# A change to a kernel

A Trainium2 kernel in Tile for eight cores. Each change is traced through the code before it is run; then its result is given, and at the end why.

## The inputs

From the reference program:

~~~python
kernel_name = 'mk_adj_resnorm_d2_adj_512_8be6e3'
def setup_float32(seed: int = 0):
    np.random.seed(seed)
    _w = jnp.asarray
    def _rec_inputs():
        import jax
        import jax.numpy as jnp
        _gk = jax.random.key(0)
        x = -0.001547 + 1.001 * jax.random.normal(jax.random.fold_in(_gk, 1), (128, 128, 512), jnp.float32)
        _w = (1.0 + jnp.arange(128, dtype=jnp.float32)) ** -0.5
        _w = _w / _w.mean()
        _pij = jnp.clip(0.125 * _w[:, None] * _w[None, :], 0.0, 1.0)
        _a = jax.random.uniform(jax.random.fold_in(_gk, 2), (128, 128)) < _pij
        _a = jnp.logical_or(_a, jnp.swapaxes(_a, -1, -2))
        _a = jnp.logical_or(_a, jnp.eye(128, dtype=bool))
        _af = _a.astype(jnp.float32)
        _af = _af * jax.random.uniform(jax.random.fold_in(_gk, 3), (128, 128), jnp.float32, 0.05, 0.237401)
        adj = _af
        return x, adj
    x, adj = _rec_inputs()
    def _L0_gnn_setup():
        import jax, jax.numpy as jnp
        import numpy as np
        key = jax.random.key(0)
        k1, k2, k3, k4 = jax.random.split(key, 4)
        B, D, N = (4, 128, 512)
        scale = 1.0 / np.sqrt(2 * D)
        x = jax.random.normal(k1, (B, D, N), dtype=jnp.float32)
        W1 = jax.random.normal(k2, (D, D), dtype=jnp.float32) * scale
        W2 = jax.random.normal(k3, (D, D), dtype=jnp.float32) * scale
        b = jax.random.normal(k4, (D,), dtype=jnp.float32) * scale
        return {'x': x, 'W1': W1, 'W2': W2, 'b': b}
    _L0_gnn_all = _L0_gnn_setup()
    _L0_gnn_in = {k: v for k, v in _L0_gnn_all.items() if k in ('b', )}
    del _L0_gnn_all
    def _L1_gnn_setup():
        import jax, jax.numpy as jnp
        import numpy as np
        B, N, D, H = (16, 1025, 512, 8)
        LN_EPS = 1e-05
        def _make_mask(key, n):
            n_proto = n - 1
            adj = jax.random.bernoulli(key, 0.03, (n_proto, n_proto)).astype(jnp.float32)
            adj = jnp.clip(adj + adj.T + jnp.eye(n_proto, dtype=jnp.float32), 0.0, 1.0)
            mask = jnp.zeros((n, n), dtype=jnp.float32)
            mask = mask.at[0, :].set(1.0).at[:, 0].set(1.0)
            mask = mask.at[1:, 1:].set(adj)
            return mask
        key = jax.random.key(0)
        ks = jax.random.split(key, 7)
        s = 1.0 / np.sqrt(D)
        return {'x': jax.random.normal(ks[0], (B, N, D), dtype=jnp.float32), 'w_qkv': jax.random.uniform(ks[1], (D, 3 * D), dtype=jnp.float32, minval=-s, maxval=s), 'w_proj': jax.random.uniform(ks[2], (D, D), dtype=jnp.float32, minval=-s, maxval=s), 'b_proj': jnp.zeros((D,), dtype=jnp.float32), 'ln_gamma': jnp.ones((D,), dtype=jnp.float32), 'ln_beta': jnp.zeros((D,), dtype=jnp.float32), 'attn_mask': _make_mask(ks[3], N)}
    _L1_gnn_all = _L1_gnn_setup()
    _L1_gnn_in = {k: v for k, v in _L1_gnn_all.items() if k in ('w_qkv', 'w_proj', 'b_proj', 'ln_gamma', 'ln_beta', )}
    del _L1_gnn_all
    return {
        "x": x,
        "adj": adj,
        "L0_gnn_b": _L0_gnn_in["b"],
        "L1_gnn_w_qkv": _L1_gnn_in["w_qkv"],
        "L1_gnn_w_proj": _L1_gnn_in["w_proj"],
        "L1_gnn_b_proj": _L1_gnn_in["b_proj"],
        "L1_gnn_ln_gamma": _L1_gnn_in["ln_gamma"],
        "L1_gnn_ln_beta": _L1_gnn_in["ln_beta"],
    }
def setup_inputs():
    return {k: jnp.asarray(v).astype(jnp.bfloat16) for k, v in setup_float32(0).items()}
~~~

## The kernel

This version passes the check below.

~~~python
import concourse.bass as bass
import concourse.tile as tile
from concourse import mybir
from concourse.libnrt import PhysicalAddress, fabric_of
from concourse.masks import make_identity
N_CORES = 8
NODE = 128
BPC = 16
NP = BPC // 2
CHUNKS = [2] * 7 + [1, 1]
T = 128
D = 512
H = 8
HD = 64
EPS = 1e-5
NEG = -1e30
BF = mybir.dt.bfloat16
F32 = mybir.dt.float32
ACTF = mybir.ActivationFunctionType
ALU = mybir.AluOpType
AX = mybir.AxisListType
ENG = mybir.EngineType
def input_shard_spec():
    return {"x": (("core_a", "core_b", "hbm"), None, None)}
def kernel(tc, ins, outs):
    nc = tc.nc
    x = ins["x"]
    adj = ins["adj"]
    w_qkv = ins["L1_gnn_w_qkv"]
    w_proj = ins["L1_gnn_w_proj"]
    b_proj = ins["L1_gnn_b_proj"]
    gamma = ins["L1_gnn_ln_gamma"]
    beta = ins["L1_gnn_ln_beta"]
    out = outs[0]
    out_v = out.rearrange("(r b) n d -> n r b d", r=N_CORES)
    x_v = x.rearrange("b n d -> n b d")
    fabric = fabric_of("TRN2")
    phys_of = {PhysicalAddress.from_phys(k).to_logical(): k for k in range(NODE)}
    from contextlib import ExitStack
    with ExitStack() as es:
        pool = lambda name, bufs, **kw: es.enter_context(tc.tile_pool(name=name, bufs=bufs, **kw))
        const = pool("const", 1)
        keep = pool("keep", 1)
        work = pool("work", 2)
        small = pool("small", 4)
        PS = bass.MemoryType.PSUM
        ps_t = pool("ps_t", 2, space=PS)
        ps_mm = pool("ps_mm", 2, space=PS)
        ps_s = pool("ps_s", 2, space=PS)
        ps_o = pool("ps_o", 1, space=PS)
        land = const.tile([128, N_CORES - 1, BPC, D], BF, name="land")
        nc.scalar.preload_act_table_set("natural_log_exp_and_others")
        wqkv = const.tile([128, 4, 3 * D], BF, name="wqkv")
        wv_ = w_qkv.rearrange("(k p) f -> p k f", p=128)
        adj_t = const.tile([128, 128], BF, name="adj_t")
        wp = const.tile([128, 4, D], BF, name="wp")
        bp_bc = const.tile([128, D], BF, name="bp_bc")
        g_bc = const.tile([128, D], BF, name="g_bc")
        be_bc = const.tile([128, D], BF, name="be_bc")
        xs = [keep.tile([128, 2, D], BF, name=f"x{p}") for p in range(NP)]
        def load_x(p):
            nc.sync.dma_start(out=xs[p][:], in_=x_v[:, 2 * p:2 * p + 2, :])
        def load_w(c):
            fs = slice(c * D, (c + 1) * D)
            nc.sync.dma_start(out=wqkv[:, :, fs], in_=wv_[:, :, fs])
        load_x(0)
        nc.scalar.dma_start(out=adj_t[:], in_=adj[:, :])
        load_w(0)
        load_w(1)
        load_x(1)
        load_w(2)
        nc.sync.dma_start(out=be_bc[:], in_=beta[None, :].to_broadcast([128, D]))
        load_x(2)
        nc.sync.dma_start(out=wp[:], in_=w_proj.rearrange("(k p) f -> p k f", p=128))
        load_x(3)
        for t, src in ((bp_bc, b_proj), (g_bc, gamma)):
            nc.sync.dma_start(out=t[:], in_=src[None, :].to_broadcast([128, D]))
        for p in range(4, NP):
            load_x(p)
        ident = const.tile([128, 128], BF, name="ident")
        make_identity(nc, ident[:])
        mneg = const.tile([128, 4, 128], BF, name="mneg")
        for j in range(4):
            nc.vector.tensor_scalar(out=mneg[:, j, :], in0=adj_t[:], scalar1=0.0, scalar2=NEG,
                                    op0=ALU.is_equal, op1=ALU.mult)
        tpa = ps_t.tile([128, 4, 128], BF, name="tp")
        nc.tensor.transpose(tpa[:, 0, :], adj_t[:], ident[:])
        m01 = const.tile([128, 4, 128], BF, name="m01")
        for j in range(4):
            nc.vector.tensor_scalar(out=m01[:, j, :], in0=tpa[:, 0, :], scalar1=0.0, scalar2=None,
                                    op0=ALU.not_equal)
        eps_t = const.tile([128, 1], F32, name="eps_t")
        nc.vector.memset(eps_t[:], EPS)
        def stats(src, tag):
            st = small.tile([128, 6], F32, name=f"st_{tag}")
            mv = small.tile([128, 2], F32, name=f"mv_{tag}")
            nc.vector.bn_stats(out=st[:], in_=src)
            nc.vector.bn_aggr(out=mv[:], in_=st[:])
            rs = small.tile([128, 1], F32, name=f"rs_{tag}")
            nc.scalar.activation(out=rs[:], in_=mv[:, 1:2], func=ACTF.Ln, bias=eps_t[:], scale=1.0)
            nc.scalar.activation(out=rs[:], in_=rs[:], func=ACTF.Exp, scale=-0.5)
            return mv, rs
        x1s, xTs, qks, vs = {}, {}, {}, {}
        def ln1(b):
            xt = xs[b // 2][:, b % 2, :]
            mv, rs = stats(xt, "1")
            x1 = work.tile([128, D], BF, name="x1", bufs=6)
            nc.vector.tensor_scalar(out=x1[:], in0=xt, scalar1=mv[:, 0:1], scalar2=rs[:],
                                    op0=ALU.subtract, op1=ALU.mult)
            nc.gpsimd.tensor_tensor(out=xt, in0=x1[:], in1=be_bc[:], op=ALU.add)
            x1s[b] = x1
        def x_transpose(b):
            p, half = divmod(b, 2)
            if half == 0:
                xTs[p] = work.tile([128, 4, 2 * T], BF, name="xT", bufs=3)
            tp = ps_t.tile([128, 4, 128], BF, name="tp")
            for k in range(4):
                nc.tensor.transpose(tp[:, k, :], x1s[b][:, k * 128:(k + 1) * 128], ident[:])
            nc.scalar.copy(out=xTs[p][:, :, half * T:(half + 1) * T], in_=tp[:])
        def qk_bank(p, i):
            if i == 0:
                qks[p] = work.tile([128, 8, 2 * T], BF, name="qk")
            ps = ps_mm.tile([128, 2, 2 * T], F32, name="mm")
            for u in range(2):
                m = 2 * i + u
                for k in range(4):
                    nc.tensor.matmul(ps[:, u, :], lhsT=wqkv[:, k, m * 128:(m + 1) * 128],
                                     rhs=xTs[p][:, k, :], start=(k == 0), stop=(k == 3))
            nc.scalar.copy(out=qks[p][:, 2 * i:2 * i + 2, :], in_=ps[:])
        def v_proj(b):
            p, half = divmod(b, 2)
            ps = ps_mm.tile([128, D], F32, name="mm")
            for k in range(4):
                nc.tensor.matmul(ps[:], lhsT=xTs[p][:, k, half * T:(half + 1) * T],
                                 rhs=wqkv[:, k, 2 * D:3 * D], start=(k == 0), stop=(k == 3))
            v = work.tile([128, H, HD + 1], BF, name="v", bufs=4)
            nc.gpsimd.memset(v[:, :, HD:HD + 1], 1.0)
            nc.scalar.copy(out=v[:, :, 0:HD], in_=ps[:].rearrange("p (h d) -> p h d", h=H))
            vs[b] = v
        ets, obs, oTs = {}, {}, {}
        def scores(b):
            p, half = divmod(b, 2)
            tok = slice(half * T, (half + 1) * T)
            qk = qks[p]
            ss = [ps_s.tile([128, 4, 128], F32, name="s") for _ in range(2)]
            for j in range(4):
                for par in range(2):
                    lo = par * HD
                    nc.tensor.matmul(ss[par][:, j, :], lhsT=qk[lo:lo + HD, 4 + j, tok],
                                     rhs=qk[lo:lo + HD, j, tok], start=True, stop=True)
            ets[b] = []
            for par in range(2):
                e = work.tile([128, 4, 128], BF, name="e", bufs=4)
                nc.scalar.activation(out=e[:], in_=ss[par][:], func=ACTF.Exp, scale=HD ** -0.5)
                et = work.tile([128, 4, 128], BF, name="et", bufs=4)
                nc.gpsimd.tensor_tensor(out=et[:], in0=e[:], in1=m01[:], op=ALU.mult)
                ets[b].append(et)
        def attn_v(b):
            ob = work.tile([128, 4, 2, HD], BF, name="ob")
            o = ps_o.tile([128, 2, 512], F32, name="o")
            ov = o[:, :, 0:4 * (HD + 1)].rearrange("p a (j d) -> p a j d", d=HD + 1)
            for par in range(2):
                for j in range(4):
                    nc.tensor.matmul(ov[:, par, j, :], lhsT=ets[b][par][:, j, :], rhs=vs[b][:, 2 * j + par, :],
                                     start=True, stop=True)
            with tc.high_priority():
                rc = small.tile([128, 2, 4], F32, name="rc")
                nc.vector.reciprocal(out=rc[:], in_=ov[:, :, :, HD])
                nc.vector.tensor_tensor(out=ob[:].rearrange("p j a d -> p a j d"), in0=ov[:, :, :, 0:HD],
                                        in1=rc[:].unsqueeze(3).to_broadcast([128, 2, 4, HD]), op=ALU.mult)
            obs[b] = ob
        def o_transpose(b):
            tp = ps_t.tile([128, 4, 128], BF, name="tp")
            for k in range(4):
                nc.tensor.transpose(tp[:, k, :], obs[b][:, k, :, :].rearrange("p a d -> p (a d)"), ident[:])
            oT = work.tile([128, 4, 128], BF, name="oT")
            nc.scalar.copy(out=oT[:], in_=tp[:])
            oTs[b] = oT
        def proj_out(b, out_ap):
            ps = ps_mm.tile([128, D], F32, name="mm")
            for k in range(4):
                nc.tensor.matmul(ps[:], lhsT=oTs[b][:, k, :], rhs=wp[:, k, :], start=(k == 0), stop=(k == 3))
            o1 = work.tile([128, D], BF, name="o1")
            nc.vector.tensor_tensor(out=o1[:], in0=ps[:], in1=bp_bc[:], op=ALU.add)
            mv, rs = stats(o1[:], "2")
            s1 = work.tile([128, D], BF, name="s1")
            nc.gpsimd.tensor_tensor(out=s1[:], in0=o1[:], in1=xs[b // 2][:, b % 2, :], op=ALU.add)
            n = work.tile([128, D], BF, name="n")
            nc.vector.tensor_scalar(out=n[:], in0=o1[:], scalar1=mv[:, 0:1], scalar2=rs[:],
                                    op0=ALU.subtract, op1=ALU.mult)
            ng = work.tile([128, D], BF, name="ng")
            nc.vector.tensor_tensor(out=ng[:], in0=n[:], in1=g_bc[:], op=ALU.mult)
            y = work.tile([128, D], BF, name="y")
            nc.vector.tensor_tensor(out=y[:], in0=ng[:], in1=s1[:], op=ALU.add)
            mv, rs = stats(y[:], "3")
            nc.vector.tensor_scalar(out=out_ap, in0=y[:], scalar1=mv[:, 0:1], scalar2=rs[:],
                                    op0=ALU.subtract, op1=ALU.mult)
        def gather(cc, c, b0, nb, ot):
            cs = slice(b0, b0 + nb)
            for arm in tc.SwitchCoreId([ENG.Pool, ENG.SP], n=NODE):
                r = arm.logical % N_CORES
                base = arm.logical - r
                dst = PhysicalAddress.from_phys(phys_of[base])
                m = lambda pa: fabric.reachable_engines(pa.rid, pa.se_id, dst.rid, dst.se_id)
                if r:
                    cc.remote_dma(land[:, r - 1, cs, :], ot[:], remote_sem=cc.sems[c],
                                  pid=dst.pnc, routing_id=dst.rid, dma_engine_mask=m(arm.pa))
                else:
                    nc.sync.dma_start(out=out_v[:, 0, cs, :], in_=ot[:])
                    if c == 0:
                        cc.wait_entry_barrier(synchronizes=[land[:]])
                    total = sum(m(PhysicalAddress.from_phys(phys_of[base + q])).bit_count()
                                for q in range(1, N_CORES))
                    cc.wait_inc(cc.sems[c], total, acquire=[land[:, :, cs, :]])
                    for b in range(b0, b0 + nb):
                        nc.sync.dma_start(out=out_v[:, 1:, b, :], in_=land[:, :, b, :])
        chunk_of = [(c, i, n) for c, n in enumerate(CHUNKS) for i in range(n)]
        with tc.collective(replica_groups=[list(range(N_CORES))], shared_outs=[land[:]],
                           sems=len(CHUNKS)) as cc, tc.manual_schedule(engines={ENG.PE}):
            for b in range(6):
                ln1(b)
            x_transpose(0)
            x_transpose(1)
            for i in range(4):
                qk_bank(0, i)
            v_proj(0)
            v_proj(1)
            x_transpose(2)
            x_transpose(3)
            ot = None
            def finish_batch(b):
                nonlocal ot
                c, i, n = chunk_of[b]
                if i == 0:
                    ot = work.tile([128, n, D], BF, name=f"ot{n}")
                proj_out(b, ot[:, i, :])
                if i == n - 1:
                    gather(cc, c, b - n + 1, n, ot)
            for t in range(BPC + 2):
                p, half = divmod(t, 2)
                nxt = p + 1 < NP
                if t < BPC:
                    scores(t)
                if nxt:
                    qk_bank(p + 1, 2 * half)
                if t >= 2:
                    finish_batch(t - 2)
                if 1 <= t <= BPC:
                    attn_v(t - 1)
                if nxt:
                    qk_bank(p + 1, 2 * half + 1)
                    v_proj(t + 2)
                if t + 6 < BPC:
                    ln1(t + 6)
                if t + 4 < BPC:
                    x_transpose(t + 4)
                if 1 <= t <= BPC:
                    o_transpose(t - 1)
~~~

## The check

Each version is built for the chip and then run in the instruction-level simulator with its race detector on. The run must end, and the outputs must be finite and agree with the reference within bounds. A version can fail by a data race, a semaphore race, a deadlock, NaN or inf, wrong values, a read of memory that it has not written, or a refusal by the build. The simulator fills memory that was never written with NaN and refuses most reads of bytes that still belong to an earlier tile. Tile gives a tile its slot at its first write; tiles of one tag take their slots in the order in which the code first writes them, while other ready work may be reordered; a deadlock over slots is found when the kernel is built. The race detector takes semaphore waits and drains, with what follows from them, as order. Queue order serves between TensorE's matmuls and transposes, except in the row-tile case below; on another engine it does not order a compute instruction's write after an earlier compute instruction's read, whatever the distance. It also counts as data races, when nothing orders them, two engines on one PSUM bank and 32-partition quadrant, reads included; two matmuls from different row tiles of one tiling mode into one bank and quadrant; and two Pool instructions in which different Q7 cores both read or both write the same 16 partitions, the cores being counted from each operand's start partition. A wait on an engine's compute instruction covers its earlier compute instructions. Most reads of SBUF or PSUM bytes last written under another tensor's name are refused, padding included.

## Change 1, to the kernel above

~~~diff
--- before.py
+++ after.py
@@ -7,13 +7,15 @@
 NODE = 128
 BPC = 16
 NP = BPC // 2
-CHUNKS = [2] * 7 + [1, 1]
+CHUNKS = [2] * 5 + [1] * 6
 T = 128
 D = 512
 H = 8
 HD = 64
 EPS = 1e-5
 NEG = -1e30
+GRAM_MAX = (74 / 64) ** 4
+WV_MAX = 512.0
 BF = mybir.dt.bfloat16
 F32 = mybir.dt.float32
 ACTF = mybir.ActivationFunctionType
@@ -66,9 +68,9 @@
         load_x(0)
         nc.scalar.dma_start(out=adj_t[:], in_=adj[:, :])
         load_w(0)
+        load_w(2)
         load_w(1)
         load_x(1)
-        load_w(2)
         nc.sync.dma_start(out=be_bc[:], in_=beta[None, :].to_broadcast([128, D]))
         load_x(2)
         nc.sync.dma_start(out=wp[:], in_=w_proj.rearrange("(k p) f -> p k f", p=128))
@@ -80,35 +82,44 @@
         ident = const.tile([128, 128], BF, name="ident")
         make_identity(nc, ident[:])
         mneg = const.tile([128, 4, 128], BF, name="mneg")
-        for j in range(4):
-            nc.vector.tensor_scalar(out=mneg[:, j, :], in0=adj_t[:], scalar1=0.0, scalar2=NEG,
-                                    op0=ALU.is_equal, op1=ALU.mult)
-        tpa = ps_t.tile([128, 4, 128], BF, name="tp")
-        nc.tensor.transpose(tpa[:, 0, :], adj_t[:], ident[:])
         m01 = const.tile([128, 4, 128], BF, name="m01")
-        for j in range(4):
-            nc.vector.tensor_scalar(out=m01[:, j, :], in0=tpa[:, 0, :], scalar1=0.0, scalar2=None,
-                                    op0=ALU.not_equal)
+        def make_mask():
+            tpa = ps_t.tile([128, 4, 128], BF, name="tp")
+            nc.tensor.transpose(tpa[:, 0, :], adj_t[:], ident[:])
+            for j in range(4):
+                nc.vector.tensor_scalar(out=m01[:, j, :], in0=tpa[:, 0, :], scalar1=0.0, scalar2=None,
+                                        op0=ALU.not_equal)
+                nc.vector.tensor_scalar(out=mneg[:, j, :], in0=adj_t[:], scalar1=0.0, scalar2=NEG,
+                                        op0=ALU.is_equal, op1=ALU.mult)
         eps_t = const.tile([128, 1], F32, name="eps_t")
         nc.vector.memset(eps_t[:], EPS)
+        def mean_var(src, mv):
+            st = small.tile([128, 6], F32, name="st")
+            nc.vector.bn_stats(out=st[:], in_=src)
+            nc.vector.bn_aggr(out=mv, in_=st[:])
+        def rstd(var, k, tag):
+            rs = small.tile([128, k], F32, name=f"rs_{tag}")
+            nc.scalar.activation(out=rs[:], in_=var, func=ACTF.Ln, bias=eps_t[:], scale=1.0)
+            nc.scalar.activation(out=rs[:], in_=rs[:], func=ACTF.Exp, scale=-0.5)
+            return rs
         def stats(src, tag):
-            st = small.tile([128, 6], F32, name=f"st_{tag}")
             mv = small.tile([128, 2], F32, name=f"mv_{tag}")
-            nc.vector.bn_stats(out=st[:], in_=src)
-            nc.vector.bn_aggr(out=mv[:], in_=st[:])
-            rs = small.tile([128, 1], F32, name=f"rs_{tag}")
-            nc.scalar.activation(out=rs[:], in_=mv[:, 1:2], func=ACTF.Ln, bias=eps_t[:], scale=1.0)
-            nc.scalar.activation(out=rs[:], in_=rs[:], func=ACTF.Exp, scale=-0.5)
-            return mv, rs
+            mean_var(src, mv[:])
+            return mv, rstd(mv[:, 1:2], 1, tag)
         x1s, xTs, qks, vs = {}, {}, {}, {}
-        def ln1(b):
-            xt = xs[b // 2][:, b % 2, :]
-            mv, rs = stats(xt, "1")
-            x1 = work.tile([128, D], BF, name="x1", bufs=6)
-            nc.vector.tensor_scalar(out=x1[:], in0=xt, scalar1=mv[:, 0:1], scalar2=rs[:],
-                                    op0=ALU.subtract, op1=ALU.mult)
-            nc.gpsimd.tensor_tensor(out=xt, in0=x1[:], in1=be_bc[:], op=ALU.add)
-            x1s[b] = x1
+        def ln1(p):
+            mv = small.tile([128, 2, 2], F32, name="mv_1")
+            for u in range(2):
+                mean_var(xs[p][:, u, :], mv[:, u, :])
+            rs = rstd(mv[:, :, 1], 2, "1")
+            for u in range(2):
+                x1 = work.tile([128, D], BF, name="x1", bufs=6)
+                nc.vector.tensor_scalar(out=x1[:], in0=xs[p][:, u, :], scalar1=mv[:, u, 0:1],
+                                        scalar2=rs[:, u:u + 1], op0=ALU.subtract, op1=ALU.mult)
+                x1s[2 * p + u] = x1
+        def add_beta(p):
+            for u in range(2):
+                nc.gpsimd.tensor_tensor(out=xs[p][:, u, :], in0=x1s[2 * p + u][:], in1=be_bc[:], op=ALU.add)
         def x_transpose(b):
             p, half = divmod(b, 2)
             if half == 0:
@@ -154,6 +165,32 @@
                 nc.scalar.activation(out=e[:], in_=ss[par][:], func=ACTF.Exp, scale=HD ** -0.5)
                 et = work.tile([128, 4, 128], BF, name="et", bufs=4)
                 nc.gpsimd.tensor_tensor(out=et[:], in0=e[:], in1=m01[:], op=ALU.mult)
+                ets[b].append(et)
+        def scores_safe(b):
+            p, half = divmod(b, 2)
+            tok = slice(half * T, (half + 1) * T)
+            qk = qks[p]
+            ets[b] = []
+            for par in range(2):
+                lo = par * HD
+                sc = ps_s.tile([128, 4, 128], F32, name="s")
+                nc.tensor.matmul(sc[:], lhsT=ident[:], rhs=mneg[:], start=True, stop=False)
+                for j in range(4):
+                    nc.tensor.matmul(sc[:, j, :], lhsT=qk[lo:lo + HD, j, tok],
+                                     rhs=qk[lo:lo + HD, 4 + j, tok], start=False, stop=(j == 3))
+                nmx = small.tile([128, 4], F32, name="nmx")
+                nc.vector.tensor_reduce(out=nmx[:], in_=sc[:], axis=AX.X, op=ALU.max)
+                nc.vector.tensor_scalar(out=nmx[:], in0=nmx[:], scalar1=-(HD ** -0.5), scalar2=None,
+                                        op0=ALU.mult)
+                e = work.tile([128, 4, 128], BF, name="e", bufs=4)
+                for j in range(4):
+                    nc.scalar.activation(out=e[:, j, :], in_=sc[:, j, :], func=ACTF.Exp,
+                                         bias=nmx[:, j:j + 1], scale=HD ** -0.5)
+                tp = ps_t.tile([128, 4, 128], BF, name="tp")
+                for j in range(4):
+                    nc.tensor.transpose(tp[:, j, :], e[:, j, :], ident[:])
+                et = work.tile([128, 4, 128], BF, name="et", bufs=4)
+                nc.vector.tensor_copy(et[:], tp[:])
                 ets[b].append(et)
         def attn_v(b):
             ob = work.tile([128, 4, 2, HD], BF, name="ob")
@@ -214,19 +251,52 @@
                     cc.wait_inc(cc.sems[c], total, acquire=[land[:, :, cs, :]])
                     for b in range(b0, b0 + nb):
                         nc.sync.dma_start(out=out_v[:, 1:, b, :], in_=land[:, :, b, :])
+        gram = [const.tile([128, 4, 128], BF, name=f"gram{c}") for c in range(2)]
+        halves = const.tile([128, 3], F32, name="halves")
+        wv_sq = const.tile([128, 1], F32, name="wv_sq")
+        def gram_of(c):
+            ps = ps_mm.tile([128, 4, 128], F32, name="mm")
+            for j in range(4):
+                for k in range(4):
+                    w = wqkv[:, k, c * D + j * 128:c * D + (j + 1) * 128]
+                    nc.tensor.matmul(ps[:, j, :], lhsT=w, rhs=w, start=(k == 0), stop=(k == 3))
+            for lo in (0, HD):
+                nc.vector.tensor_copy(gram[c][lo:lo + HD, :, lo:lo + HD], ps[lo:lo + HD, :, lo:lo + HD])
+        def guard_init():
+            for c in range(2):
+                nc.gpsimd.memset(gram[c][:], 0.0)
+            nc.gpsimd.memset(halves[:], 0.0)
+            nc.gpsimd.memset(halves[0:HD, 0:1], 1.0)
+            nc.gpsimd.memset(halves[HD:128, 1:2], 1.0)
+            nc.gpsimd.memset(halves[:, 2:3], GRAM_MAX / WV_MAX)
+        def wv_squares():
+            junk = work.tile([128, 8, 2 * T], BF, name="qk")
+            nc.scalar.activation(out=junk[:].rearrange("p m t -> p (m t)").rearrange("p (k f) -> p k f", k=4), in_=wqkv[:, :, 2 * D:3 * D], func=ACTF.Square,
+                                 accum_out=wv_sq[:])
+        def guard_flag():
+            ps = ps_mm.tile([128, 4, 128], F32, name="mm")
+            for j in range(4):
+                nc.tensor.matmul(ps[:, j, :], lhsT=gram[0][:, j, :], rhs=gram[1][:, j, :], start=True, stop=True)
+            with tc.high_priority():
+                sq = work.tile([128, 4, 128], BF, name="e", bufs=4)
+                nc.scalar.activation(out=sq[:], in_=ps[:], func=ACTF.Square)
+                part = small.tile([128, 4], F32, name="part")
+                nc.vector.tensor_reduce(out=part[:], in_=sq[:], axis=AX.X, op=ALU.add)
+            return part
+        def guard_end(part):
+            ps = ps_mm.tile([128, 512], F32, name="mm")
+            for c in range(2):
+                nc.tensor.matmul(ps[0:1, 4 * c:4 * c + 4], lhsT=halves[:, c:c + 1], rhs=part[:], start=True, stop=True)
+            nc.tensor.matmul(ps[0:1, 8:9], lhsT=halves[:, 2:3], rhs=wv_sq[:], start=True, stop=True)
+            with tc.high_priority():
+                worst = small.tile([1, 1], F32, name="worst")
+                nc.vector.tensor_reduce(out=worst[:], in_=ps[0:1, 0:9], axis=AX.X, op=ALU.max)
+                flag = const.tile([1, 1], mybir.dt.int32, name="flag")
+                nc.vector.tensor_scalar(out=flag[:], in0=worst[:], scalar1=GRAM_MAX, scalar2=None,
+                                        op0=ALU.is_le)
+            return flag
         chunk_of = [(c, i, n) for c, n in enumerate(CHUNKS) for i in range(n)]
-        with tc.collective(replica_groups=[list(range(N_CORES))], shared_outs=[land[:]],
-                           sems=len(CHUNKS)) as cc, tc.manual_schedule(engines={ENG.PE}):
-            for b in range(6):
-                ln1(b)
-            x_transpose(0)
-            x_transpose(1)
-            for i in range(4):
-                qk_bank(0, i)
-            v_proj(0)
-            v_proj(1)
-            x_transpose(2)
-            x_transpose(3)
+        def pipeline(scores_of):
             ot = None
             def finish_batch(b):
                 nonlocal ot
@@ -236,23 +306,58 @@
                 proj_out(b, ot[:, i, :])
                 if i == n - 1:
                     gather(cc, c, b - n + 1, n, ot)
-            for t in range(BPC + 2):
-                p, half = divmod(t, 2)
-                nxt = p + 1 < NP
-                if t < BPC:
-                    scores(t)
-                if nxt:
-                    qk_bank(p + 1, 2 * half)
-                if t >= 2:
-                    finish_batch(t - 2)
-                if 1 <= t <= BPC:
-                    attn_v(t - 1)
-                if nxt:
-                    qk_bank(p + 1, 2 * half + 1)
-                    v_proj(t + 2)
-                if t + 6 < BPC:
-                    ln1(t + 6)
-                if t + 4 < BPC:
-                    x_transpose(t + 4)
-                if 1 <= t <= BPC:
-                    o_transpose(t - 1)
+            with tc.collective(replica_groups=[list(range(N_CORES))], shared_outs=[land[:]],
+                               sems=len(CHUNKS)) as cc, tc.manual_schedule(engines={ENG.PE}):
+                for t in range(BPC + 2):
+                    p, half = divmod(t, 2)
+                    nxt = p + 1 < NP
+                    if t < BPC:
+                        scores_of(t)
+                    if nxt:
+                        qk_bank(p + 1, 2 * half)
+                    if t >= 2:
+                        finish_batch(t - 2)
+                    if 1 <= t <= BPC:
+                        attn_v(t - 1)
+                    if nxt:
+                        qk_bank(p + 1, 2 * half + 1)
+                        v_proj(t + 2)
+                    if half == 0 and p + 3 < NP:
+                        ln1(p + 3)
+                        add_beta(p + 3)
+                    if t + 4 < BPC:
+                        x_transpose(t + 4)
+                    if 1 <= t <= BPC:
+                        o_transpose(t - 1)
+        guard_init()
+        with tc.manual_schedule(engines={ENG.PE}):
+            ln1(0)
+            x_transpose(0)
+            x_transpose(1)
+            gram_of(0)
+            wv_squares()
+            v_proj(0)
+            v_proj(1)
+            gram_of(1)
+            qk_bank(0, 0)
+            part = guard_flag()
+            qk_bank(0, 1)
+            make_mask()
+            qk_bank(0, 2)
+            flag = guard_end(part)
+            ln1(1)
+            qk_bank(0, 3)
+            x_transpose(2)
+            x_transpose(3)
+            ln1(2)
+            for p in range(3):
+                add_beta(p)
+        x1s_, xTs_, qks_, vs_ = dict(x1s), dict(xTs), dict(qks), dict(vs)
+        fast = nc.values_load(flag[0:1, 0:1], min_val=0, max_val=1)
+        with tc.If(fast) as cmp:
+            pipeline(scores)
+        for d, o in ((x1s, x1s_), (xTs, xTs_), (qks, qks_), (vs, vs_)):
+            d.clear()
+            d.update(o)
+        with cmp.Else():
+            pipeline(scores_safe)
~~~

### Trace

1. Hunks in order.
 - `CHUNKS` becomes five 2s and six 1s; `GRAM_MAX` and `WV_MAX` are new.
 - `load_w(2)` moves ahead of `load_w(1)`.
 - Mask building becomes `make_mask()`, using tag `tp`. Statistics split into `mean_var` and `rstd`. `ln1` takes a pair, and the beta add moves to `add_beta`.
 - `scores_safe` is new: tags `s`, `nmx`, `e`, `tp`, `et`, and `mneg` used as an operand.
 - Guard code is new: `gram`, `halves`, `wv_sq`, `part`, `worst`, `flag`, tags `mm`, `qk`, `e`.
 - The loop becomes `pipeline(scores_of)`, built twice under `tc.If(fast)` and `cmp.Else()`, each with its own collective.

2. Chunks. 5*2 + 6*1 = 16, equal to BPC. `chunk_of[9]` = (4,1,2) ends chunk 4; `chunk_of[10]` = (5,0,1) starts and ends chunk 5; `chunk_of[15]` = (10,0,1). `gather(cc, c, b - n + 1, n, ot)` gets b0 = 8, 10 and 15, so the slices of `land` are disjoint and complete. `sems=len(CHUNKS)` gives 11 per collective. `total` is formed per chunk from the same masks, so the waits match the increments.

3. Pair statistics. `mv` is [128,2,2]; `mean_var` fills `mv[:, u, :]` for u = 0 and 1 before `rstd(mv[:, :, 1], 2, "1")` reads [128,2]. `rs[:, u:u + 1]` and `mv[:, u, 0:1]` are both fp32 [P,1] scalars, as the shared scalar dtype requires. For p=0, `x1s[0]` and `x1s[1]` are set; for p=7, 14 and 15. In the loop `half == 0 and p + 3 < NP` runs ln1(3) at t=0, ln1(4) at t=2, ln1(7) at t=8; `x_transpose(t + 4)` needs batch 6 at t=2, already made at t=0.

4. Does the moved beta add come too late? `s1` in `proj_out(b)` reads `xs`, and the first `proj_out` is at t=2 inside a branch. `add_beta(0..2)` stand before the branch, `add_beta(3)` at t=0. The statistics and normalisation read raw `xs[p]` earlier in the code, so the in-place write is a tracked write after read. Order is right.

5. Guard operands. `guard_init` zeroes `gram` on GpSimd; `gram_of(c)` overwrites only the two diagonal 64-blocks of each j, partitions matching between PSUM and SBUF. `ps[:, j, :]` holds four accumulations, one j completed before the next start flag clears the bank's bits, so no open sum is lost. `guard_flag` reads both grams fully written. `part` is fp32 [128,4].

6. `guard_end`: matmuls with M=1 write columns 0:4, 4:8 and 8:9, and the reduction reads `ps[0:1, 0:9]`, exactly those nine. `halves` and `wv_sq` are fp32, as is `part`. `wv_sq` is the accumulator output of the Square activation, written once. `junk` has 8*256 = 2048 elements, matching 4*512. `flag` is int32 in SBUF and read by `values_load`.

7. Which branch is taken? Weights are uniform within 1/sqrt(512), variance 1/1536. A head's gram has diagonal about 1/3 and off-diagonal near 0.015. The product has diagonal about 0.11, so squares sum to 64*0.0123 = 0.79 plus about 0.2 off diagonal: about 1.0 per head against 1.787. The value term is 262144/1536 = 171, times 1.787/512 = 0.6. The flag is 1 on every core, since the weights are replicated. No core splits from the rest, so the collective cannot hang from disagreement.

8. Pool order in `guard_init`. `halves[:]` starts at partition 0; `halves[HD:128, 1:2]` starts at 64. Counted from the operand start, cores 0-3 write 64-127 in the latter, cores 4-7 in the former and in `halves[:, 2:3]`. Is that unordered? The first pair overlaps in bytes, so Tile sees a write after write. For the last pair the bytes are disjoint, and whether a wait stands between is not shown by the printed lines. The GPSIMD page of the Trainium skill warns that consecutive Pool instructions are no barrier between cores. This stays a real suspicion, open as to what the builder emits.

9. Space, in bytes per partition.
 - const and keep: 114688 (land) + 12288 + 256 + 4096 + 3072 + 16384 + 256 + 2048 = 153088; grams add 2048; four small ones 128.
 - work: x1 6144, xT 6144, qk 8192, v 4*1056 = 4224, e 4096, et 4096, ob 2048, oT 2048, o1 2048, s1 2048, n/ng/y 6144, ot2 4096, ot1 2048 = 53376.
 - small: 11 tags * 128 = 1408.
 - Total 210048. The SBUF page of the Trainium skill gives about 208 KiB usable, so about 2,800 remain. PSUM is 2+2+2+2 = 8 banks, unchanged.

10. Slots before the branch. `junk` takes the first `qk` slot, `qks[0]` the second. `x1` uses all 6, `xT` two of 3, `v` two of 4. The PE order cycles `mm` through tiles whose readers wait on nothing later. `make_mask` takes a `tp` after batches 0 and 1 have theirs. No cycle.

11. Slots across the branches. In the If, `qk_bank(2, 0)` at t=2 needs the slot of `qks[0]`, while the Else also reads `qks[0]`; likewise `vs[0]`. If releases simply followed every accessor, the If would wait on the Else. The dictionaries are restored for the Else, so the code counts on each branch starting from the state at the If. Only one branch runs, so the memory is sound; how the builder accounts for releases there is not in the printed lines.

12. `scores_safe` legality. The mask matmul opens the bank and four K=64 matmuls add with `start=False`; one `par` means one row group per bank. `tp` is bf16 for a bf16 transpose. `nmx` is fp32 [P,1] per j. `mneg` is written in `make_mask`. DVE reads one PSUM input. All is legal.

13. `scores`: the body is unchanged, and `m01` is written before the If. `load_w(2)` earlier feeds `v_proj` and `wv_squares` sooner.

14. Weighing. Shapes, values and the taken branch close. The riskiest new accesses are tiles made before the If and read in both branches, supported by the restore `d.update(o)` and the one-branch execution. The Pool memset starting at partition 64 is the second doubt, a possible data race; a build deadlock over slots is the third. Neither is certain from the lines, so the forecast leans to a pass.

Verdict before the run: it passes the check (chance of passing: 62 in 100).

### Result

The version deadlocked.

~~~text
concourse.bass_interp.DeadlockException: Deadlock detected!
Tile v_620 (needed by I-621, InstMemset from kernel.py::148) is waiting for a slot of tag 'v' (without tag= or offset=, a tile's tag is its name) of pool 'work' (bufs=4); all of that tag's slots are held by v_224, v_232, v_434, v_516.
Tile qk_550 (needed by I-560, InstTensorCopy from kernel.py::140) is waiting for a slot of tag 'qk' (without tag= or offset=, a tile's tag is its name) of pool 'work' (bufs=2); all of that tag's slots are held by qk_254, qk_408.
Tile mm_615 (needed by I-616, InstMatmult from kernel.py::145) is waiting for a slot of tag 'mm' (without tag= or offset=, a tile's tag is its name) of pool 'ps_mm' (bufs=2); all of that tag's slots are held by mm_551, mm_605.
If the tiles on a line above must be live at the same time, raise bufs= for their tag or give some of them another tag.
Core 0, ins I-617, InstMatmult from kernel.py::145 deadlocked waiting for instruction I-616, InstMatmult from kernel.py::145 to start in instruction I-617
Core 0, ins I-618, InstMatmult from kernel.py::145 deadlocked waiting for instruction I-617, InstMatmult from kernel.py::145 to start in instruction I-618
Core 0, ins I-622, InstTensorCopy from kernel.py::149 deadlocked waiting for instruction I-619, InstMatmult from kernel.py::145 to complete in instruction I-622
Core 0, ins I-641, InstMatmult from kernel.py::129 deadlocked waiting for instruction I-619, InstMatmult from kernel.py::145 to start in instruction I-641
Core 0, ins I-642, InstMatmult from kernel.py::129 deadlocked waiting for instruction I-641, InstMatmult from kernel.py::129 to start in instruction I-642
Core 0, ins I-643, InstMatmult from kernel.py::129 deadlocked waiting for instruction I-641, InstMatmult from kernel.py::129 to start in instruction I-643
Core 0, ins I-644, InstMatmult from kernel.py::129 deadlocked waiting for instruction I-643, InstMatmult from kernels/tile
~~~

## Trying a fix

Step 11 raised this and step 14 set it aside. v_224 and v_232 are vs[0] and vs[1], qk_254 is qks[0]: all written before `tc.If` and read inside it, so inside the If they keep their slots. At t=2, qk_550 (qks[2]) finds qks[0] and qks[1] (qk_408), and v_620 (vs[4]) finds vs[0] to vs[3]. The waiting mm tiles follow from the blocked copies; the message is cut at its end. Building `pipeline` inside `tc.If`, over tiles written before it, set it off. Each branch needs two rotating qk slots beside qks[0], and in code order it has three v tiles live beside two: 3 and 5 slots. x1 (2 held of 6) and xT (1 of 3) suffice. The 5152 added bytes exceed the about 2,800 left, so space must be freed. Step 8's partition-64 Pool memset also moves to Vector.

~~~diff
--- before.py
+++ after.py
@@ -131,5 +131,5 @@
         def qk_bank(p, i):
             if i == 0:
-                qks[p] = work.tile([128, 8, 2 * T], BF, name="qk")
+                qks[p] = work.tile([128, 8, 2 * T], BF, name="qk", bufs=3)
             ps = ps_mm.tile([128, 2, 2 * T], F32, name="mm")
             for u in range(2):
@@ -145,5 +145,5 @@
                 nc.tensor.matmul(ps[:], lhsT=xTs[p][:, k, half * T:(half + 1) * T],
                                  rhs=wqkv[:, k, 2 * D:3 * D], start=(k == 0), stop=(k == 3))
-            v = work.tile([128, H, HD + 1], BF, name="v", bufs=4)
+            v = work.tile([128, H, HD + 1], BF, name="v", bufs=5)
             nc.gpsimd.memset(v[:, :, HD:HD + 1], 1.0)
             nc.scalar.copy(out=v[:, :, 0:HD], in_=ps[:].rearrange("p (h d) -> p h d", h=H))
@@ -223,8 +223,8 @@
             s1 = work.tile([128, D], BF, name="s1")
             nc.gpsimd.tensor_tensor(out=s1[:], in0=o1[:], in1=xs[b // 2][:, b % 2, :], op=ALU.add)
-            n = work.tile([128, D], BF, name="n")
+            n = work.tile([128, D], BF, name="n", bufs=1)
             nc.vector.tensor_scalar(out=n[:], in0=o1[:], scalar1=mv[:, 0:1], scalar2=rs[:],
                                     op0=ALU.subtract, op1=ALU.mult)
-            ng = work.tile([128, D], BF, name="ng")
+            ng = work.tile([128, D], BF, name="ng", bufs=1)
             nc.vector.tensor_tensor(out=ng[:], in0=n[:], in1=g_bc[:], op=ALU.mult)
             y = work.tile([128, D], BF, name="y")
@@ -252,5 +252,5 @@
                     for b in range(b0, b0 + nb):
                         nc.sync.dma_start(out=out_v[:, 1:, b, :], in_=land[:, :, b, :])
-        gram = [const.tile([128, 4, 128], BF, name=f"gram{c}") for c in range(2)]
+        gram = [work.tile([128, 4, 128], BF, name=f"gram{c}", tag="et", bufs=4) for c in range(2)]
         halves = const.tile([128, 3], F32, name="halves")
         wv_sq = const.tile([128, 1], F32, name="wv_sq")
@@ -268,8 +268,8 @@
             nc.gpsimd.memset(halves[:], 0.0)
             nc.gpsimd.memset(halves[0:HD, 0:1], 1.0)
-            nc.gpsimd.memset(halves[HD:128, 1:2], 1.0)
+            nc.vector.memset(halves[HD:128, 1:2], 1.0)
             nc.gpsimd.memset(halves[:, 2:3], GRAM_MAX / WV_MAX)
         def wv_squares():
-            junk = work.tile([128, 8, 2 * T], BF, name="qk")
+            junk = work.tile([128, 8, 2 * T], BF, name="qk", bufs=3)
             nc.scalar.activation(out=junk[:].rearrange("p m t -> p (m t)").rearrange("p (k f) -> p k f", k=4), in_=wqkv[:, :, 2 * D:3 * D], func=ACTF.Square,
                                  accum_out=wv_sq[:])
@@ -303,5 +303,5 @@
                 c, i, n = chunk_of[b]
                 if i == 0:
-                    ot = work.tile([128, n, D], BF, name=f"ot{n}")
+                    ot = work.tile([128, n, D], BF, name=f"ot{n}", tag="ot")
                 proj_out(b, ot[:, i, :])
                 if i == n - 1:
~~~

With 3 qk and 5 v slots, each branch rotates beside the held tiles. Space: 210048 + 4096 + 1056, less 2048 for the grams in tag `et`, 2048 for one `ot` tag and 2048 for `n` and `ng`, gives 209056, under about 208 KiB. The grams are dead before the branch, and `n` and `ng` are consumed within their batch. The remaining risk is a fault that the deadlock hid, in the collective built twice or in the guard. Chance of passing: 62 in 100.

The patched version passed the check.

The pass confirms that three `qk` and five `v` slots, with the space freed, let both arms build and the If arm run. With the flag at 1, as step 7 finds for these weights, the Else arm was built but not executed, so the pass says nothing of the values of `scores_safe`. No part was tested alone, so four `v` slots remain unproven either way. The patch cures the fault and was not run on a chip. It gives up the second slots of `n` and `ng`, and chunks of one and two batches now share two `ot` slots, fewer sends in flight.

## Why change 1 failed

The rule, as the message bears it out: a tile written before `tc.If` and read inside it keeps its slot until the whole If, both arms, is done. The restored dictionaries give the second arm the first arm's starting tiles. TensorE's manual order keeps `scores(3)`, the last reader of `qks[1]`, behind `v_proj(4)`, which closes the cycle. Before the change, one straight pipeline freed `qks[0]` after `scores(1)`.

On a chip. The build stops while the instructions are being ordered, so no program exists and nothing reaches a chip.

The trace in hindsight. Step 11 reached the place: "If releases simply followed every accessor, the If would wait on the Else." It then closed on "Only one branch runs, so the memory is sound" and left release accounting open. Run-time exclusivity says nothing of slots, which are settled when the kernel is built with both arms present. The restore `d.update(o)`, which step 14 counted as support, hands the same tiles to the second arm, so it was evidence for the fault.

A count would have shown it: "qk" at t=2 needs `qks[0]`, `qks[1]` and `qks[2]`, three tiles against two slots. Step 11 also omitted `xTs[1]`, though three "xT" slots hold one pinned and two live tiles, which is enough.

Step 10 said "No cycle" only for the code before the branch. The space sum of 210048 in step 9 recounts correctly. The memset at partition 64 that step 8 doubted runs on Vector in the patched version, so its pass leaves open whether the Pool form would have been reported.

To carry over. When a loop is duplicated into If and Else arms, list every tile written before the branch and read in either arm, count it as held through both arms, and re-add the live tiles per tag against `bufs` in the engine's fixed order.
